# A change to a kernel

A Trainium2 kernel in raw Bass. Each change is traced through the code before it is run; then its result is given, and at the end why.

## The inputs

From the reference program:

~~~python
kernel_name = 'mk_gnn_preln_d4_gnn_r8_1de7f8'
~~~

The reference program's inputs, by name, type and shape:

~~~text
x: float32 [1250, 1024]
src: int32 [20000]
dst: int32 [20000]
edge_type_8: int32 [20000]
edge_weight: float32 [20000]
L0_gnn_bias: float32 [1024]
L1_gnn_W_self0: float32 [1024, 1024]
L1_gnn_W_neigh0: float32 [1024, 1024]
L1_gnn_b0: float32 [1024]
L1_gnn_W_self1: float32 [1024, 1024]
L1_gnn_W_neigh1: float32 [1024, 1024]
L1_gnn_b1: float32 [1024]
L2_gnn_W: float32 [1024, 1024]
L2_gnn_b: float32 [1024]
L3_gnn_weight: float32 [8, 1024, 1024]
L3_gnn_root: float32 [1024, 1024]
L3_gnn_bias: float32 [1024]
L3_gnn_w_gate: float32 [2048, 1024]
L3_gnn_b_gate: float32 [1024]
~~~

## The kernel

This version passes the check below. Parts that the changes do not touch are left out, as marked.

~~~python
import concourse.bass as bass
from concourse import mybir
from contextlib import ExitStack
FP32 = mybir.dt.float32
F32R = mybir.dt.float32r
BF16 = mybir.dt.bfloat16
I32 = mybir.dt.int32
ALU = mybir.AluOpType
ACT = mybir.ActivationFunctionType
P = 128
NODES = 1250
FEATURES = 1024
EDGES = 20000
RELATIONS = 8
HALF = FEATURES // 2
KT = HALF // P
TILES = -(-NODES // P)
ROWS = [min(P, NODES - P * n) for n in range(TILES)]
PADDED = TILES * P
CHUNKS = [(0, 4), (4, 7), (7, 10)]
WIDTH = [sum(ROWS[a:b]) for a, b in CHUNKS]
START = [P * a for a, _ in CHUNKS]
GROUPS = 2 * TILES
FRONTS = KT * len(CHUNKS)
EDGE_ROWS = 125
EDGE_COLS = EDGES // EDGE_ROWS
QUADS = EDGE_COLS // 4
TABLES = 2
SPARE = 4 * P
ZERO_PIECES = 10 * RELATIONS
# ... lines 31 to 36 stand in the diff
SOURCES = [("x", 0, True, True), ("x", 1, False, True),
           ("x1", 0, True, True), ("x1", 1, False, True), ("x1", 0, False, True),
           ("g", 0, True, False), ("g", 1, False, False),
# ... lines 40 to 43 left out
STEPS = [(False, 0, "edge", 0), (False, 1, "edge", 1),
# ... lines 45 to 47 left out
         (False, 9, "root", 0)] + [(True, 9, "rel", 0)] * RELATIONS + [
         (False, 10, "root", 1)] + [(True, 10, "rel", 1)] * RELATIONS + [
# ... lines 50 to 53 left out
EPOCHS = [(1, "add", "x1", "x", "b0", True), (5, "relu", "g", None, "b10", False),
          (9, "add", "x2", "x1", "b11", True), (11, "relu_add", "x3", "x2", "b2", True),
          (29, "none", "u", None, "b3", False), (LAST, "gate", "out", "x3", "bg", False)]
EPOCH_END = {e[0]: n for n, e in enumerate(EPOCHS)}
LAST_USE = [max(s for s, t in enumerate(STEPS) if t[1] == v) for v in range(len(SOURCES))]
# ... lines 59 to 74 stand in the diff
          root, b3, gate, bg, out):
    def dram(name, shape):
        return nc.dram_tensor(name, shape, FP32, kind="Internal").ap()
    wtab = [dram(f"wtab{j}", (NW + SPARE, 1)) for j in range(TABLES)]
    atab = dram("atab", (NA + SPARE, 1))
    rtab = dram("rtab", (RELATIONS * NA + SPARE, 1))
    rows_of = {"x": x, "out": out}
    for name in ("x1", "x2", "x3", "g", "u"):
        rows_of[name] = dram(name, (NODES, FEATURES))
    weights = {"self0": self0, "neigh0": neigh0, "self1": self1, "neigh1": neigh1, "gcn": gcn,
               "root": root, "gate": gate, "rel": rel.rearrange("r k o -> (r k) o")}
    bias = {"b0": b0, "b10": b10, "b11": b11, "b2": b2, "b3": b3, "bg": bg}
# ... lines 87 to 90 left out
    with ctx:
# ... lines 92 to 94 left out
        def place(name, shape, dt, at=None):
            size = 2 if dt == BF16 else 4
            for d in shape[1:]:
                size *= d
            if at is None:
                at = top[0]
                top[0] = -(-(at + size) // 32) * 32
                assert top[0] <= base + 212768, (name, top[0] - base)
            return nc.alloc_sbuf_tensor_at(name, shape, dt, offset=at)
        def sem(name):
            return ctx.enter_context(nc.semaphore(name))
        h_hi = place("h_hi", [P, TILES, HALF], F32R)
        h_lo = place("h_lo", [P, TILES, HALF], F32R)
        pt_hi_at = top[0]
        pt_hi = [place(f"pt_hi{i}", [P, KT, WIDTH[i]], F32R) for i in range(2)]
        pt_lo = [place(f"pt_lo{i}", [P, KT, WIDTH[i]], F32R) for i in range(2)]
        w_raw_at = top[0]
# ... lines 112 to 114 left out
        acc = place("acc", [P, TILES, FEATURES], FP32)
        counts_at = top[0]
        a_chunk = [place(f"a_chunk{i}", [P, TILES, WIDTH[i]], F32R) for i in range(2)]
        rows = place("rows", [P, 2, FEATURES], FP32)
# ... lines 119 to 122 left out
        cnt_r = place("cnt_r", [P, EDGE_COLS], FP32)
        idx_slot = place("idx_slot", [P, 2, 4], I32)
        val_slot = place("val_slot", [P, 2, 4], FP32)
        moments = place("moments", [P, TILES, 2], FP32)
        partial = place("partial", [P, 2, 2, 6], FP32)
        std = place("std", [P, TILES], FP32)
        scale = place("scale", [P, TILES], FP32)
        shift = place("shift", [P, TILES], FP32)
        deg_inv = place("deg_inv", [P, TILES], FP32)
        deg_std = place("deg_std", [P, TILES], FP32)
# ... lines 133 to 138 stand in the diff
        def prep(name, shape, dt):
            size = 2 if dt == BF16 else 4
            for d in shape[1:]:
                size *= d
            t = place(name, shape, dt, at[0])
            at[0] += -(-size // 32) * 32
            return t
        same = prep("same", [P, 2, 4, 4 * P], BF16)
        before = prep("before", [P, 2, 4, P], BF16)
# ... lines 148 to 154 left out
        tot = prep("tot", [P, 2, 4, 2], FP32)
        own = prep("own", [P, 2, 4, 2], FP32)
        by_type = prep("by_type", [P, 2, 4, 2 * RELATIONS], FP32)
# ... lines 158 to 169 stand in the diff
        dst_lo = prep("dst_lo", [P, EDGE_COLS], FP32)
# ... lines 171 to 177 stand in the diff
        zeros = prep("zeros", [P, NODES], FP32)
        assert at[0] <= counts_at + TILES * (WIDTH[0] + WIDTH[1]) * 4
        at[0] = -(-(base) // 32) * 32
# ... lines 181 to 188 left out
        banks = [ctx.enter_context(nc.psum_tensor(f"bank{i}", [P, 512], FP32)) for i in range(8)]
        front_bank, dense_bank, deg_bank = banks[0:3], banks[3:7], banks[7]
# ... lines 191 to 199 left out
        zeroed = {name: sem(f"zeroed_{name}") for name in "war"}
# ... lines 201 to 207 left out
        added = {"w": [sem(f"added_w{j}") for j in range(TABLES)],
                 "a": [sem("added_a")], "r": [sem("added_r")]}
        in_loaded = [sem(f"in_loaded{i}") for i in range(WSUM)]
# ... lines 211 to 220 left out
        acc_done = sem("acc_done")
        hot_ready = sem("hot_ready")
        hot_used = sem("hot_used")
        degrees_ready = sem("degrees_ready")
        deg_root = sem("deg_root")
# ... lines 226 to 228 left out
        tail_done = sem("tail_done")
        rows_loaded = [sem(f"rows_loaded{i}") for i in range(2)]
        u_loaded = [sem(f"u_loaded{i}") for i in range(2)]
        t_ready = sem("t_ready")
        h_hi_ready = sem("h_hi_ready")
# ... lines 234 to 239 stand in the diff
        def row_free(use):
# ... lines 241 to 252 stand in the diff
            for i, a in enumerate((src, dst, etype)):
                sp.dma_start(edges_i[0:EDGE_ROWS, i, :], a.rearrange("(p t) -> p t", p=EDGE_ROWS)).then_inc(edges_in, 16)
            sp.dma_start(edge_w[0:EDGE_ROWS, :], eweight.rearrange("(p t) -> p t", p=EDGE_ROWS)).then_inc(edges_in, 16)
            sp.wait_ge(consts, 2)
            for name, tabs, n, width in (("w", wtab, NW, FEATURES), ("a", [atab], NA, NODES)):
                for tab in tabs:
                    piece = tab[0:n].rearrange("(p c w) o -> p c (w o)", p=P, w=width)
                    sp.dma_start(piece, zeros[:, None, 0:width].to_broadcast((P, piece.shape[1], width))).then_inc(zeroed[name], 16)
                if name == "w":
# ... lines 262 to 270 stand in the diff
                        sp.wait_ge(w_lo_ready, KT * s)
                    sp.dma_start(w_raw[:, k, :], weights[name][bass.ds(first_row + P * k, P), :]).then_inc(raw_loaded[k], 16)
            def load_in(q, src_ap):
                if q >= WSUM:
                    sp.wait_ge(in_added, q - WSUM + 1)
                sp.dma_start(in_buf[:, q % WSUM, :], src_ap).then_inc(in_loaded[q % WSUM], 16)
            def load_edge_weights(s):
                if s == 0:
                    sp.wait_ge(idx_ready, 2 + QUADS)
                    for j in range(TABLES):
                        sp.wait_ge(added["w"][j], 16 * (1 + 2 * QUADS))
# ... lines 282 to 288 left out
            def load_counts(c, g, tab, first_row, fronts_then=None):
                cols = slice(START[c], START[c] + WIDTH[c])
                region = a_chunk[c % 2][:, :, 0:WIDTH[c]].bitcast(FP32)
                sp.wait_ge(added["r" if tab is rtab2 else "a"][0], 16 * (1 + EDGE_COLS))
                if fronts_then is not None:
                    sp.wait_ge(front_done, fronts_then)
                sp.dma_start(region, tab[bass.ds(first_row, PADDED), cols].rearrange("(n p) d -> p n d", p=P)).then_inc(a_loaded[c % 2], 16)
            def load_row(u, ap, width):
                if u >= 2:
                    sp.wait_ge(*row_free(u - 2))
                sp.dma_start(rows[0:ap.shape[0], u % 2, 0:width], ap).then_inc(rows_loaded[u % 2], 16)
            def source(v):
                name, half, _, _ = SOURCES[v]
                for n in range(TILES):
                    load_row(ROW_AT["source", v, n], rows_of[name][P * n:P * n + ROWS[n], HALF * half:HALF * (half + 1)], HALF)
# ... lines 304 to 329 stand in the diff
                g = G_BEFORE[s]
                if name == "rel":
                    with sp.Fori(0, RELATIONS) as r:
                        fronts_then = [sp.snap(FRONTS * (s + r) + o) for o in (2 * KT - FRONTS, 0, KT)]
                        first = sp.snap(r * PADDED)
                        load_weights(s + r, r * FEATURES + HALF * half, "rel")
                        for c, then in ((1, 0), (0, 1), (2, 2)):
                            load_counts(c, g + r, rtab2, first, fronts_then[then])
                    s += RELATIONS
                else:
# ... lines 340 to 346 stand in the diff
                        sp.wait_ge(front_done, FRONTS * s)
                        load_counts(0, g, atab2, 0)
                    if FIRST_USE[v] == s:
                        if s - 1 in EPOCH_END:
                            epoch_end(EPOCH_END[s - 1])
# ... lines 352 to 355 left out
                    if graph:
                        sp.wait_ge(front_done, FRONTS * s + KT)
                        load_counts(2, g, atab2, 0)
                    s += 1
            e = len(EPOCHS) - 1
            for j in range(TILES + 1):
                if j < TILES:
                    load_row(ROW_AT["rest", e, j], rows_of["x3"][P * j:P * j + ROWS[j], :], FEATURES)
# ... lines 364 to 366 left out
                        sp.wait_ge(w_lo_ready, KT * len(STEPS))
                    sp.dma_start(w_raw[0:ROWS[j], j % 2, :], rows_of["u"][P * j:P * j + ROWS[j], :]).then_inc(u_loaded[j % 2], 16)
                n = j - 1
                if n >= 0:
                    sp.wait_ge(out_ready, n + 1)
                    sp.dma_start(out[P * n:P * n + ROWS[n], :], acc[0:ROWS[n], n, :]).then_inc(stored[n % 2], 16)
            for i in range(2):
                sp.wait_ge(stored[i], 16 * 5 * len(EPOCHS))
        @block.gpsimd
# ... lines 376 to 381 stand in the diff
            pool.iota(spare_i[:, :], pattern=[[P, 4]], base=0, channel_multiplier=1).then_inc(consts, 1)
            pool.iota(iota_i[:, :], pattern=[[1, P]], base=0, channel_multiplier=0).then_inc(consts, 1)
# ... lines 384 to 388 left out
            for name, tabs in (("w", wtab), ("a", [atab]), ("r", [rtab])):
                for tab, link in zip(tabs, added[name]):
                    pool.dma_start(tab[tab.shape[0] - SPARE:].rearrange("(p c) o -> p (c o)", p=P), zeros[:, 0:4]).then_inc(link, 16)
            copied = 0
            for name, idx, val, tabs in (("w", idx_w, wsum, wtab), ("a", idx_a, cnt_a, [atab]),
                                                ("r", idx_r, cnt_r, [rtab])):
                sems, T = added[name], len(tabs)
                zeros_of = 16 * (ZERO_PIECES if name == "r" else T)
                with pool.Fori(0, QUADS // 2) as i:
                    for b in range(2):
# ... lines 399 to 404 left out
                        pool.tensor_copy(val_slot[:, b, :], val[:, bass.ds(4 * q, 4)]).then_inc(slot_ready, 1)
                        pool.wait_ge(zeroed[name], zeros_of)
                        pool.wait_ge(slot_ready, copies)
                        for j in range(4):
                            pool.indirect_dma_start(
                                out=tabs[b % T], out_offset=bass.IndirectOffsetOnAxis(ap=idx_slot[:, b, j:j + 1], axis=0),
                                in_=val_slot[:, b, j:j + 1], in_offset=None, compute_op=ALU.add).then_inc(sems[b % T], 16)
# ... lines 412 to 415 left out
        def _(act):
            def pt_slot_free(s, c):
                value = GROUPS * s + (0, -GROUPS + 2 * CHUNKS[1][1], 2 * CHUNKS[0][1])[c]
                if not isinstance(value, int) or value > 0:
                    act.wait_ge(dense_done, value)
            def split_weights_hi(s, k):
                if isinstance(s, int) and s < 2:
                    act.wait_ge(in_added, WSUM * s + (TABLES - 1) * (k + 1))
                else:
                    act.wait_ge(raw_loaded[k], 16 * (s + 1))
# ... lines 426 to 433 stand in the diff
                            pt_slot_free(s, c)
                        act.wait_ge(front_done, FRONTS * s + unit + 1)
# ... lines 436 to 443 stand in the diff
            def source_tile(v, n, m=None, e=None):
                name, half, from_acc, norm = SOURCES[v]
                r, count = ROWS[n], TILES * v + n + 1
                if from_acc:
                    s_in = acc[0:r, n, 0:HALF]
                    if e == 1:
                        act.wait_ge(tail_done, TILES * TAILS[1] + n + 1)
                    if e == 4:
                        act.wait_ge(acc_done, GROUPS * EPOCHS[4][0] + 2 * (n + 1))
                else:
                    u = ROW_AT["source", v, n]
                    s_in = rows[0:r, u % 2, 0:HALF]
                    act.wait_ge(rows_loaded[u % 2], 16 * (u // 2 + 1))
# ... lines 457 to 461 left out
                if norm:
                    nc.scalar.activation(t, s_in, ACT.Relu, scale=scale[0:r, n:n + 1], bias=shift[0:r, n:n + 1]).then_inc(t_ready, 1)
                else:
                    nc.scalar.activation(t, s_in, ACT.Copy).then_inc(t_ready, 1)
                if v and n == 0:
                    act.wait_ge(front_done, FRONTS * (LAST_USE[v - 1] + 1))
                act.wait_ge(t_ready, count)
                nc.scalar.activation(h_hi[0:r, n, :], t, ACT.Copy).then_inc(h_hi_ready, 1)
            def sources_after(s):
                v = STEPS[s + 1][1]
# ... lines 472 to 483 stand in the diff
                else:
                    for n in range(TILES):
                        source_tile(v, n, None, e)
            def spread(q, b):
                if not isinstance(q, int) or q:
                    act.wait_ge(cast_done, q)
                act.wait_ge(keys_ready, 1)
                for j in range(4):
                    last = nc.scalar.activation(diag[:, b, j, :], ident_f[:, :], ACT.Copy, scale=key[:, bass.ds(4 * q + j, 1)])
                last.then_inc(diag_ready, 1)
            def copy_row(q, b):
                if not isinstance(q, int) or q:
# ... lines 496 to 499 left out
            with act.Fori(0, QUADS // 2 - 1) as i:
                for b in range(2):
                    spread(2 * i + b + 1, 1 - b)
                    copy_row(2 * i + b, b)
            spread(QUADS - 1, 1)
# ... lines 505 to 512 stand in the diff
                    with act.Fori(0, RELATIONS) as r:
# ... lines 514 to 520 stand in the diff
            e = len(EPOCHS) - 1
            for n in range(TILES):
                r, u = ROWS[n], ROW_AT["rest", e, n]
                act.wait_ge(rows_loaded[u % 2], 16 * (u // 2 + 1))
                if n >= 2:
                    act.wait_ge(out_ready, n - 1)
                nc.scalar.activation(w_raw[0:r, 2 + n % 2, :], rows[0:r, u % 2, :], ACT.Relu, scale=scale[0:r, n:n + 1], bias=shift[0:r, n:n + 1])
# ... lines 528 to 530 left out
        def _(pe):
            def mm(o, l, r, start, stop, **kw):
                return nc.tensor.matmul(o, l, r, start=start, stop=stop, **kw)
            def cast(q, b):
# ... lines 535 to 537 left out
                mm(cast_bank[b][:, :], ones_f[:, :], diag[:, b, :, :].rearrange("p j c -> p (j c)"), True, True).then_inc(cast_done, 1)
            def sum_equal(q, b):
# ... lines 540 to 542 left out
                for c in range(4):
                    sums = stat_bank[b][:, COLS * c:COLS * c + COLS]
                    for j in range(4):
                        last = mm(sums, same[:, b, j, P * c:P * c + P],
                                  values[:, bass.ds(COLS * (2 * (4 * q + j) + (1 if j < c else 0)), COLS)], j == 0, j == 3)
                        if j == 0:
                            mm(sums[:, 0:RELATIONS], before[:, b, c, :], values[:, bass.ds(COLS * (2 * (4 * q + c) + 1), RELATIONS)], False, False)
                last.then_inc(stat_done, 1)
            cast(0, 0)
            with pe.Fori(0, QUADS // 2 - 1) as i:
                for b in range(2):
                    cast(2 * i + b + 1, 1 - b)
                    sum_equal(2 * i + b, b)
# ... lines 556 to 571 stand in the diff
                else:
                    pe.wait_ge(a_loaded[c % 2], 16 * (g + 1) if c == 1 else 16 * (2 * g + 1 + c // 2))
            def front(s, c, graph, v, g, with_self=False):
                a, b = CHUNKS[c]
                for f in range(KT):
                    unit = KT * c + f
                    cols = slice(P * f, P * f + P)
                    bank = front_bank[unit % 3]
# ... lines 580 to 583 left out
                    if not isinstance(s, int) or s or unit >= 3:
                        pe.wait_ge(front_lo, FRONTS * s + unit - 2)
                    if graph:
                        for n in range(TILES):
# ... lines 588 to 590 left out
                            last = mm(bank[:, 0:WIDTH[c]], h_lo[0:k, n, cols], counts, False, n == TILES - 1)
                    else:
                        for n in range(a, b):
                            if f == 0:
                                pe.wait_ge(h_ready, TILES * v + n + 1)
                            k, first, second = ROWS[n], P * (n - a) // (2 * P) * 2 * P, (n - a) % 2
                            out, unit_of = bank[:, first:first + 2 * P], ident_wide[0:k, P * (1 - second):P * (3 - second)]
                            mm(out, h_hi[0:k, n, cols], unit_of, second == 0, False)
                            last = mm(out, h_lo[0:k, n, cols], unit_of, False, second == 1 or n == b - 1)
                    last.then_inc(front_done, 1)
            def dense(s, c):
                if c == 0:
                    pe.wait_ge(w_lo_ready, KT * (s + 1))
                pe.wait_ge(front_lo, FRONTS * s + KT * (c + 1))
                for n in range(*CHUNKS[c]):
                    m, o = ROWS[n], P * (n - CHUNKS[c][0])
                    for half in range(2):
                        group = 2 * n + half
                        if not isinstance(s, int) or s or group >= 4:
                            pe.wait_ge(acc_done, GROUPS * s + group - 3)
                        bank = dense_bank[group % 4][0:m, :]
                        cols = slice(512 * half, 512 * half + 512)
                        for f in range(KT):
                            hi, lo = pt_hi[c % 2][:, f, o:o + m], pt_lo[c % 2][:, f, o:o + m]
                            mm(bank, hi, w_hi[:, f, cols], f == 0, False)
# ... lines 616 to 621 stand in the diff
                dense(s, 0)
                front(s, 2, graph, v, g, with_self)
# ... lines 624 to 626 left out
            while s < len(STEPS):
                graph, v, name, half = STEPS[s]
                g = G_BEFORE[s]
                if name == "rel":
                    with pe.Fori(0, RELATIONS) as r:
# ... lines 632 to 637 left out
        def _(dve):
            V = nc.vector
            count = [0]
            def link(ins):
                count[0] += 1
                ins.then_inc(small, 1)
                dve.wait_ge(small, count[0])
# ... lines 645 to 649 left out
            V.memset(deg_std[:, :], 1.0).then_inc(same_ready, 2)
# ... lines 651 to 669 left out
            for name, k, ok in rows_and_masks:
                last = V.tensor_tensor(quads(off[name][:, :]), quads(k[:, :]), spare[name][:, :].unsqueeze(1).to_broadcast((P, QUADS, 4)), ALU.subtract)
# ... lines 672 to 683 left out
            for a in range(2):
                last = V.tensor_copy(by_edge[:, :, a, 2 * RELATIONS:COLS], part[:, :, :].rearrange("p c t -> p t c"))
# ... lines 686 to 691 left out
            last = V.scalar_tensor_tensor(out=dst_tile[:, :], in0=dst_tile[:, :], scalar=float(RELATIONS) / P, in1=type_f, op0=ALU.mult, op1=ALU.add)
            last.then_inc(keys_ready, 1)
            dve.wait_ge(keys_ready, 1)
            def mark(q, b):
# ... lines 696 to 698 left out
                for j in range(4):
                    last = V.tensor_scalar(same[:, b, j, :], key_row[:, b, :], key[:, bass.ds(4 * q + j, 1)], None, ALU.is_equal)
                last.then_inc(equal_done, 1)
                dve.wait_ge(equal_done, q + 1)
                for j in range(4):
                    last = V.tensor_tensor(before[:, b, j, :], same[:, b, j, P * j:P * j + P], below[:, :], ALU.mult)
                last.then_inc(same_ready, 1)
            def take_sums(q, b):
                cols = bass.ds(4 * q, 4)
# ... lines 708 to 710 left out
                V.tensor_tensor(by_type[:, b, :, :], sums[:, :, 0:2 * RELATIONS], types, ALU.mult).then_inc(sum_step, 1)
# ... lines 712 to 714 left out
                V.tensor_reduce(own[:, b, :, :], by_type[:, b, :, :].rearrange("p j (a c) -> p j a c", a=2), mybir.AxisListType.X, ALU.add).then_inc(sum_step, 1)
                dve.wait_ge(sum_step, 2 * q + 2)
                for m, (name, count_of) in enumerate((("w", tot), ("a", tot), ("r", own))):
                    last = V.scalar_tensor_tensor(out=idx_f[:, b, m, :], in0=count_of[:, b, :, 0], scalar=0.5, in1=off[name][:, cols],
                                                  op0=ALU.is_lt, op1=ALU.mult)
                last.then_inc(row_done, 1)
                V.tensor_copy(cnt_a[:, cols], tot[:, b, :, 1])
                V.tensor_copy(cnt_r[:, cols], own[:, b, :, 1])
                dve.wait_ge(row_done, q + 1)
# ... lines 724 to 732 stand in the diff
                                           of[:, cols].unsqueeze(2).to_broadcast((P, BATCH, width)), ALU.is_equal)
                last.then_inc(hot_ready, 1)
            def take_degrees():
                dve.wait_ge(hot_used, BATCHES)
                rel = deg_bank[:, 0:RELATIONS * TILES]
                link(V.tensor_reduce(deg_inv[:, :], rel.rearrange("p (n r) -> p n r", r=RELATIONS), mybir.AxisListType.X, ALU.add))
                V.tensor_scalar(rel_inv[:, :], rel, 1.0, None, ALU.max)
                V.tensor_scalar(deg_std[:, :], deg_inv[:, :], 1.0, None, ALU.add).then_inc(degrees_ready, 1)
# ... lines 741 to 750 stand in the diff
                    last = V.bn_stats(partial[0:r, n % 2, i, :], acc[0:r, n, HALF * i:HALF * (i + 1)])
                link(last)
                V.bn_aggr(moments[0:r, n, :], partial[0:r, n % 2, :, :].rearrange("p a b -> p (a b)")).then_inc(moments_ready, 1)
            def take_norm(m, n, e):
                r, c = ROWS[n], slice(n, n + 1)
                dve.wait_ge(std_ready, TILES * m + n + 1)
                link(V.reciprocal(scale[0:r, c], std[0:r, c]))
                if e == 2:
                    link(V.tensor_tensor(scale[0:r, c], scale[0:r, c], dinv[0:r, c], ALU.mult))
                V.scalar_tensor_tensor(out=shift[0:r, c], in0=moments[0:r, n, 0:1], scalar=-1.0, in1=scale[0:r, c],
                                       op0=ALU.mult, op1=ALU.mult).then_inc(norm_ready, 1)
            def source_lo(v, n):
                r = ROWS[n]
                dve.wait_ge(h_hi_ready, TILES * v + n + 1)
                V.tensor_tensor(h_lo[0:r, n, :], t_buf[0:r, n % 2, :], h_hi[0:r, n, :].bitcast(FP32), ALU.subtract).then_inc(h_ready, 1)
            def tail(e, n):
                last, how, _, _, _, _ = EPOCHS[e]
                r = ROWS[n]
                dve.wait_ge(acc_done, GROUPS * last + 2 * (n + 1))
                if how == "relu":
                    V.tensor_scalar(acc[0:r, n, :], acc[0:r, n, :], 0.0, None, ALU.max).then_inc(tail_done, 1)
                    return
# ... lines 773 to 782 stand in the diff
                th, h3, x3, z = w_raw[0:r, n % 2, :], w_raw[0:r, 2 + n % 2, :], rows[0:r, u % 2, :], acc[0:r, n, :]
                dve.wait_ge(gate_act, n + 1)
                link(V.tensor_tensor(th, th, h3, ALU.subtract))
                dve.wait_ge(acc_done, GROUPS * LAST + 2 * (n + 1))
                V.tensor_tensor(h3, h3, x3, ALU.add)
# ... lines 788 to 822 stand in the diff
                    for j in range(TABLES - 1):
                        q = WSUM * s + (TABLES - 1) * k + j
                        dve.wait_ge(in_loaded[q % WSUM], 16 * (q // WSUM + 1))
# ... lines 826 to 828 left out
                        V.tensor_tensor(w_raw[:, k, :], w_raw[:, k, :], in_buf[:, q % WSUM, :], ALU.add).then_inc(in_added, 1)
            def add_self_loops(g, c):
                a, b = CHUNKS[c]
                dve.wait_ge(a_loaded[c % 2], 16 * (g + 1) if c == 1 else 16 * (2 * g + 1 + c // 2))
                for n in range(a, b):
                    w = ROWS[n]
                    block_n = a_chunk[c % 2][0:w, n, P * (n - a):P * (n - a) + w]
                    last = V.tensor_tensor(block_n, block_n.bitcast(FP32), ident[0:w, 0:w].bitcast(FP32), ALU.add)
                last.then_inc(self_added, 1)
            def step(s, graph, name, half, r=None, jobs=None):
                def low_part(unit):
                    c, f = divmod(unit, KT)
                    dve.wait_ge(front_hi, FRONTS * s + unit + 1)
                    V.tensor_tensor(pt_lo[c % 2][:, f, 0:WIDTH[c]], front_bank[unit % 3][:, 0:WIDTH[c]],
                                    pt_hi[c % 2][:, f, 0:WIDTH[c]].bitcast(FP32), ALU.subtract).then_inc(front_lo, 1)
                def add_group(group):
                    n, o = divmod(group, 2)
                    m = ROWS[n]
                    dve.wait_ge(dense_done, GROUPS * s + group + 1)
                    tile = acc[0:m, n, 512 * o:512 * o + 512]
                    bank = dense_bank[group % 4][0:m, :]
                    if graph:
                        by = rel_inv[0:m, bass.ds(RELATIONS * n + r, 1)] if r is not None else (dinv if name == "gcn" else deg_inv)[0:m, n:n + 1]
                        V.scalar_tensor_tensor(out=tile, in0=bank, scalar=by, in1=tile, op0=ALU.mult, op1=ALU.add).then_inc(acc_done, 1)
                    else:
                        V.tensor_tensor(tile, bank, tile, ALU.add).then_inc(acc_done, 1)
# ... lines 855 to 859 left out
                for f in range(KT):
                    low_part(f)
                    dve.wait_ge(w_hi_ready, KT * s + f + 1)
# ... lines 863 to 883 stand in the diff
                    mark(2 * i + b + 1, 1 - b)
                    take_sums(2 * i + b, b)
# ... lines 886 to 889 left out
            for n in range(TILES):
                take_moments(0, n)
                if n:
                    take_norm(0, n - 1, -1)
                if n > 1:
                    source_lo(0, n - 2)
# ... lines 896 to 907 stand in the diff
                if name == "rel":
                    with dve.Fori(0, RELATIONS - 1) as r:
                        step(s + r, graph, name, half, r)
                    s += RELATIONS
# ... lines 912 to 917 stand in the diff
           "L3_gnn_bias", "L3_gnn_w_gate", "L3_gnn_b_gate"]
def kernel(**inputs):
# ... lines 920 to 925 left out
    for name in _INPUTS:
        a = _np.ascontiguousarray(inputs[name])
        arrays[f"in_{name}"] = a
        args.append(nc.dram_tensor(f"in_{name}", a.shape, _mybir.dt.from_np(a.dtype), kind="ExternalInput").ap())
# ... lines 930 to 933 left out
~~~

## The check

Each version is built for the chip and then run in the instruction-level simulator with its race detector on. The run must end, and the outputs must be finite and agree with the reference within bounds. A version can fail by a data race, a semaphore race, a deadlock, NaN or inf, wrong values, a read of memory that it has not written, or a refusal by the build. The simulator fills memory that was never written with NaN and refuses most reads of bytes that still belong to an earlier tile.

## Change 1, to the kernel above

~~~diff
--- before.py
+++ after.py
@@ -31,6 +31,7 @@
 COLS = 2 * RELATIONS + 3
 BATCH = 8
 BATCHES = EDGE_COLS // BATCH
+BATCH_AT = {sg: i for i, sg in enumerate([(2, g) for g in range(1, 13)] + [(3, g) for g in range(BATCHES - 12)])}
 NW = FEATURES * FEATURES
 NA = PADDED * NODES
 EPS = 1e-5
@@ -59,16 +60,21 @@
 FIRST_USE = [min(s for s, t in enumerate(STEPS) if t[1] == v) for v in range(len(SOURCES))]
 FIRST_GRAPH = min(s for s, t in enumerate(STEPS) if t[0])
 MOMENTS = {-1: 0, 0: 1, 2: 2, 3: 3}
-TAILS = {0: 0, 1: 1, 2: 2, 3: 3}
+EARLY = 3
+TAILS = {1: 0, 3: 1}
+ADDS = {0: 0, 2: 1}
 WSUM = KT * (TABLES - 1)
-ZERO_BY_ACT = 4 * FRONTS
+ZERO_FROM = 2
 ROW_USES = []
 for _v, (_, _, _from_acc, _) in enumerate(SOURCES):
     for _e, _ep in enumerate(EPOCHS[:-1]):
-        if FIRST_USE[_v] == _ep[0] + 1 and _ep[3]:
+        if FIRST_USE[_v] == _ep[0] + 1 and _ep[1] == "relu_add":
             ROW_USES += [("rest", _e, n) for n in range(TILES)]
     if not _from_acc:
         ROW_USES += [("source", _v, n) for n in range(TILES)]
+    for _e, _ep in enumerate(EPOCHS):
+        if _ep[1] == "add" and FIRST_USE[_v] == (EPOCHS[_e - 1][0] + 1 if _e else 0):
+            ROW_USES += [("bias", _e, 0)]
 ROW_USES += [("rest", len(EPOCHS) - 1, n) for n in range(TILES)]
 ROW_AT = {u: i for i, u in enumerate(ROW_USES)}
 def build(nc, x, src, dst, etype, eweight, b0, self0, neigh0, b10, self1, neigh1, b11, gcn, b2, rel,
@@ -133,6 +139,7 @@
         dinv = place("dinv", [P, TILES], FP32)
         rel_inv = place("rel_inv", [P, RELATIONS * TILES], FP32)
         eps = place("eps", [P, 1], FP32)
+        few_zeros = place("few_zeros", [P, NODES // 5], FP32)
         in_buf = place("in_buf", [P, WSUM, FEATURES], FP32, counts_at)
         late_at = counts_at + 27200
         at = [counts_at]
@@ -158,12 +165,12 @@
         spare_i = prep("spare_i", [P, 4], I32)
         spare = {name: prep(f"spare_{name}", [P, 4], FP32) for name in "war"}
         idx_f = prep("idx_f", [P, 2, 3, 4], FP32)
-        assert max(at[0], counts_at + WSUM * FEATURES * 4) <= late_at, at[0] - counts_at
+        assert at[0] <= counts_at + WSUM * FEATURES * 4, at[0] - counts_at
         at[0] = late_at
         diag = place("diag", [P, 2, 4, P], FP32, pt_hi_at)
         key_row = place("key_row", [P, 2, 4 * P], FP32, pt_hi_at + 2 * 4 * P * 4)
         values = place("values", [P, EDGE_COLS * 2 * COLS], BF16, w_raw_at)
-        at_late, at[0] = at[0], pt_hi_at + 4 * 4 * P * 4
+        at_late, at[0] = at[0], counts_at + WSUM * FEATURES * 4
         iota_i = prep("iota_i", [P, P], I32)
         iota = prep("iota", [P, P], FP32)
         lo_i = prep("lo_i", [P, EDGE_COLS], I32)
@@ -171,7 +178,7 @@
         dst_tile = prep("dst_tile", [P, EDGE_COLS], FP32)
         hot_lo = prep("hot_lo", [P, 2, BATCH, P], BF16)
         hot_tile = prep("hot_tile", [P, 2, BATCH, RELATIONS * TILES], BF16)
-        assert at[0] <= w_raw_at
+        assert at[0] <= late_at
         at[0] = at_late
         idx_a = prep("idx_a", [P, EDGE_COLS], I32)
         cnt_a = prep("cnt_a", [P, EDGE_COLS], FP32)
@@ -234,6 +241,7 @@
         h_ready = sem("h_ready")
         stored = [sem(f"stored{i}") for i in range(2)]
         acc_set = sem("acc_set")
+        bias_added = sem("bias_added")
         gate_act = sem("gate_act")
         out_ready = sem("out_ready")
         block = ctx.enter_context(nc.Block())
@@ -241,12 +249,14 @@
             kind, which, n = ROW_USES[use]
             if kind == "source":
                 return t_ready, TILES * which + n + 1
+            if kind == "bias":
+                return bias_added, TILES * (ADDS[which] + 1)
             if which == len(EPOCHS) - 1:
                 return out_ready, n + 1
             return tail_done, TILES * TAILS[which] + n + 1
         def zero_piece(eng, i):
-            piece = rtab[i * P * NODES:(i + 1) * P * NODES].rearrange("(p w) o -> p (w o)", p=P)
-            eng.dma_start(piece, zeros[:, :]).then_inc(zeroed["r"], 16)
+            piece = rtab[i * P * NODES:(i + 1) * P * NODES].rearrange("(p c w) o -> p c (w o)", p=P, c=5)
+            eng.dma_start(piece, few_zeros[:, None, :].to_broadcast((P, 5, NODES // 5))).then_inc(zeroed["r"], 16)
         @block.sync
         def _(sp):
             sp.wait_ge(consts, 1)
@@ -262,9 +272,6 @@
                     full = TILES - 1
                     sp.dma_start(acc[:, 0:full, :], x[0:full * P, :].rearrange("(n p) f -> p n f", p=P)).then_inc(x_in, 16)
                     sp.dma_start(acc[0:ROWS[full], full, :], x[full * P:, :]).then_inc(x_in, 16)
-            for i in range(ZERO_PIECES - ZERO_BY_ACT):
-                sp.wait_ge(added["w"][i % 2], 16 * (1 + 4 * (i // 2)))
-                zero_piece(sp, i)
             def load_weights(s, first_row, name):
                 for k in range(KT):
                     if k == 0 and not (isinstance(s, int) and s == 0):
@@ -304,26 +311,32 @@
             def epoch_end(e):
                 last, how, to, rest, _, _ = EPOCHS[e]
                 v = next(v for v in range(len(SOURCES)) if FIRST_USE[v] == last + 1)
-                for j in range(TILES + 2):
-                    if rest and j < TILES:
+                for j in range(TILES + 4):
+                    if how == "relu_add" and j < TILES:
                         load_row(ROW_AT["rest", e, j], rows_of[rest][P * j:P * j + ROWS[j], :], FEATURES)
                     n = j - 1
                     if 0 <= n < TILES:
-                        if how == "none":
+                        if e in TAILS:
+                            sp.wait_ge(tail_done, TILES * TAILS[e] + n + 1)
+                        else:
                             sp.wait_ge(acc_done, GROUPS * last + 2 * (n + 1))
-                        else:
-                            sp.wait_ge(tail_done, TILES * TAILS[e] + n + 1)
                         sp.dma_start(rows_of[to][P * n:P * n + ROWS[n], :], acc[0:ROWS[n], n, :]).then_inc(stored[n % 2], 16)
-                    n = j - 2
+                    n = j - 4
                     if 0 <= n:
                         sp.wait_ge(stored[n % 2], 16 * (5 * e + n // 2 + 1))
                         set_acc(e + 1, v, n)
+                if e + 1 in ADDS:
+                    load_bias(e + 1)
             def set_acc(e, v, n):
                 sp.wait_ge(t_ready, TILES * v + n + 1)
-                b = bias[EPOCHS[e][4]].rearrange("(o f) -> o f", o=1)
-                sp.dma_start(acc[0:ROWS[n], n, :], b.to_broadcast((ROWS[n], FEATURES))).then_inc(acc_set, 16)
-            for n in range(TILES):
-                set_acc(0, 0, n)
+                if e in ADDS:
+                    start = rows_of[EPOCHS[e][3]][P * n:P * n + ROWS[n], :]
+                else:
+                    start = bias[EPOCHS[e][4]].rearrange("(o f) -> o f", o=1).to_broadcast((ROWS[n], FEATURES))
+                sp.dma_start(acc[0:ROWS[n], n, :], start).then_inc(acc_set, 16)
+            def load_bias(e):
+                load_row(ROW_AT["bias", e, 0], bias[EPOCHS[e][4]].rearrange("(o f) -> o f", o=1).to_broadcast((P, FEATURES)), FEATURES)
+            load_bias(0)
             s = 0
             while s < len(STEPS):
                 graph, v, name, half = STEPS[s]
@@ -340,7 +353,7 @@
                     if name != "edge":
                         load_weights(s, HALF * half, name)
                     if s == FIRST_GRAPH:
-                        sp.wait_ge(zeroed["r"], 16 * ZERO_PIECES)
+                        sp.wait_ge(hot_used, BATCHES)
                     if graph:
                         sp.wait_ge(front_done, FRONTS * s - FRONTS + 2 * KT)
                         load_counts(1, g, atab2, 0)
@@ -376,6 +389,7 @@
         def _(pool):
             pool.memset(edges_i[:, :, :], 2000)
             pool.memset(edge_w[:, :], 0.0).then_inc(consts, 1)
+            pool.memset(few_zeros[:, :], 0.0)
             pool.memset(zeros[:, :], 0.0).then_inc(consts, 1)
             pool.memset(ones_f[:, :], 1.0).then_inc(consts, 1)
             pool.memset(eps[:, :], EPS).then_inc(consts, 1)
@@ -426,8 +440,11 @@
                 if not (isinstance(s, int) and s == 0):
                     act.wait_ge(dense_done, GROUPS * s)
                 nc.scalar.activation(w_hi[:, k, :], w_raw[:, k, :], ACT.Copy).then_inc(w_hi_ready, 1)
-            def fronts(s):
+            def fronts(s, early_roots=None):
                 for c in range(3):
+                    if c == 2 and early_roots is not None:
+                        for n in range(EARLY):
+                            root_of_variance(early_roots, n)
                     for f in range(KT):
                         unit = KT * c + f
                         if f == 0:
@@ -436,8 +453,8 @@
                         nc.scalar.activation(pt_hi[c % 2][:, f, 0:WIDTH[c]], front_bank[unit % 3][:, 0:WIDTH[c]], ACT.Copy).then_inc(front_hi, 1)
                         if c == 0:
                             split_weights_hi(s, f)
-                        if isinstance(s, int) and FRONTS * s + unit < ZERO_BY_ACT:
-                            zero_piece(act, ZERO_PIECES - ZERO_BY_ACT + FRONTS * s + unit)
+                        if isinstance(s, int) and 0 <= FRONTS * (s - ZERO_FROM) + unit < ZERO_PIECES:
+                            zero_piece(act, FRONTS * (s - ZERO_FROM) + unit)
             def root_of_variance(m, n):
                 act.wait_ge(moments_ready, TILES * m + n + 1)
                 nc.scalar.activation(std[0:ROWS[n], n:n + 1], moments[0:ROWS[n], n, 1:2], ACT.Sqrt, bias=eps[0:ROWS[n], :]).then_inc(std_ready, 1)
@@ -472,12 +489,13 @@
                 if FIRST_USE[v] != s + 1:
                     return
                 e = EPOCH_END.get(s)
-                boundary(v, e)
-            def boundary(v, e):
+                boundary(v, e, EARLY)
+            def boundary(v, e, early=0):
                 m = MOMENTS.get(e) if e is not None else None
                 if m is not None:
                     for n in range(TILES):
-                        root_of_variance(m, n)
+                        if n >= early:
+                            root_of_variance(m, n)
                         if n:
                             source_tile(v, n - 1, m, e)
                     source_tile(v, TILES - 1, m, e)
@@ -505,8 +523,6 @@
             copy_row(QUADS - 2, 0)
             copy_row(QUADS - 1, 1)
             boundary(0, -1)
-            act.wait_ge(degrees_ready, 1)
-            nc.scalar.activation(deg_std[:, :], deg_std[:, :], ACT.Sqrt).then_inc(deg_root, 1)
             s = 0
             while s < len(STEPS):
                 if STEPS[s][2] == "rel":
@@ -514,7 +530,10 @@
                         fronts(s + r)
                     s += RELATIONS
                 else:
-                    fronts(s)
+                    fronts(s, MOMENTS.get(EPOCH_END.get(s)))
+                    if s == FIRST_GRAPH - 1:
+                        act.wait_ge(degrees_ready, 1)
+                        nc.scalar.activation(deg_std[:, :], deg_std[:, :], ACT.Sqrt).then_inc(deg_root, 1)
                     s += 1
                 if s < len(STEPS):
                     sources_after(s - 1)
@@ -556,16 +575,12 @@
             cast(QUADS - 1, 1)
             sum_equal(QUADS - 2, 0)
             sum_equal(QUADS - 1, 1)
-            def count_batch(batch, b, first, last):
+            def count_batch(batch):
                 pe.wait_ge(hot_ready, batch + 1)
                 for j in range(BATCH):
-                    ins = mm(deg_bank[:, 0:RELATIONS * TILES], hot_lo[:, b, j, :], hot_tile[:, b, j, :], first and j == 0, last and j == BATCH - 1)
+                    ins = mm(deg_bank[:, 0:RELATIONS * TILES], hot_lo[:, batch % 2, j, :], hot_tile[:, batch % 2, j, :],
+                             batch == 0 and j == 0, batch == BATCHES - 1 and j == BATCH - 1)
                 ins.then_inc(hot_used, 1)
-            count_batch(0, 0, True, False)
-            with pe.Fori(0, BATCHES // 2 - 1) as i:
-                count_batch(2 * i + 1, 1, False, False)
-                count_batch(2 * i + 2, 0, False, False)
-            count_batch(BATCHES - 1, 1, False, True)
             def counts_loaded(c, g, with_self=False):
                 if with_self:
                     pe.wait_ge(self_added, 3 * (g - FIRST_SELF) + c + 1)
@@ -616,6 +631,8 @@
                             mm(bank, hi, w_lo[:, f, cols], False, False)
                             last = mm(bank, lo, w_hi[:, f, cols], False, f == KT - 1)
                         last.then_inc(dense_done, 1)
+                        if isinstance(s, int) and (s, group - 2) in BATCH_AT:
+                            count_batch(BATCH_AT[s, group - 2])
             def step(s, graph, v, g, with_self=False):
                 for c in range(2):
                     front(s, c, graph, v, g, with_self)
@@ -724,9 +741,9 @@
                 for m, (name, idx) in enumerate((("w", idx_w), ("a", idx_a), ("r", idx_r))):
                     last = V.tensor_tensor(idx[:, cols], idx_f[:, b, m, :], spare[name][:, :], ALU.add)
                 last.then_inc(idx_ready, 1)
-            def make_hot(batch, b):
-                cols = bass.ds(BATCH * batch, BATCH)
-                if not isinstance(batch, int) or batch > 1:
+            def make_hot(batch):
+                cols, b = slice(BATCH * batch, BATCH * batch + BATCH), batch % 2
+                if batch > 1:
                     dve.wait_ge(hot_used, batch - 1)
                 for out_t, of, width in ((hot_lo, dst_lo, P), (hot_tile, dst_tile, RELATIONS * TILES)):
                     last = V.tensor_tensor(out_t[:, b, :, :], iota[:, 0:width].unsqueeze(1).to_broadcast((P, BATCH, width)),
@@ -741,10 +758,10 @@
                 link(V.tensor_scalar(deg_inv[:, :], deg_inv[:, :], 1.0, None, ALU.max))
                 V.reciprocal(deg_inv[:, :], deg_inv[:, :])
                 V.reciprocal(rel_inv[:, :], rel_inv[:, :])
-                dve.wait_ge(deg_root, 1)
-                link(V.reciprocal(dinv[:, :], deg_std[:, :]))
-            def take_moments(m, n):
+            def take_moments(m, n, e=-1):
                 r = ROWS[n]
+                if e >= 0 and e not in TAILS:
+                    dve.wait_ge(acc_done, GROUPS * EPOCHS[e][0] + 2 * (n + 1))
                 if TILES * m + n >= 2:
                     dve.wait_ge(moments_ready, TILES * m + n - 1)
                 for i in range(2):
@@ -773,10 +790,7 @@
                 u = ROW_AT["rest", e, n]
                 dve.wait_ge(rows_loaded[u % 2], 16 * (u // 2 + 1))
                 rest = rows[0:r, u % 2, :]
-                if how == "add":
-                    V.tensor_tensor(acc[0:r, n, :], acc[0:r, n, :], rest, ALU.add).then_inc(tail_done, 1)
-                else:
-                    V.scalar_tensor_tensor(out=acc[0:r, n, :], in0=acc[0:r, n, :], scalar=0.0, in1=rest, op0=ALU.max, op1=ALU.add).then_inc(tail_done, 1)
+                V.scalar_tensor_tensor(out=acc[0:r, n, :], in0=acc[0:r, n, :], scalar=0.0, in1=rest, op0=ALU.max, op1=ALU.add).then_inc(tail_done, 1)
                 dve.wait_ge(tail_done, TILES * TAILS[e] + n + 1)
             def final(n):
                 r, u = ROWS[n], ROW_AT["rest", len(EPOCHS) - 1, n]
@@ -788,35 +802,30 @@
                 link(V.tensor_tensor(th, th, z, ALU.mult))
                 V.tensor_tensor(z, th, h3, ALU.add).then_inc(out_ready, 1)
             def after_step(s):
-                jobs = [[] for _ in range(13)]
+                jobs = [[] for _ in range(GROUPS + 1)]
                 if s == LAST:
                     for n in range(TILES):
-                        jobs[n if n < 8 else 2 * n - 7].append(lambda n=n: final(n))
+                        jobs[max(9 + n, 2 * n + 2)].append(lambda n=n: final(n))
                     return jobs
                 v = STEPS[s + 1][1]
                 if FIRST_USE[v] != s + 1:
                     return jobs
                 e = EPOCH_END.get(s)
+                if e is None:
+                    for n in range(TILES):
+                        jobs[8 + n].append(lambda n=n: source_lo(v, n))
+                    return jobs
                 for n in range(TILES):
-                    slot = n if n < 8 or e is None else 2 * n - 7
-                    if e is None:
-                        jobs[slot].append(lambda n=n: source_lo(v, n))
-                        continue
-                    if EPOCHS[e][1] != "none":
-                        jobs[slot].append(lambda n=n: tail(e, n))
+                    if e in TAILS:
+                        jobs[2 * n + 2].append(lambda n=n: tail(e, n))
                     if EPOCHS[e][5]:
-                        m = MOMENTS[e]
-                        jobs[slot].append(lambda n=n: take_moments(m, n))
+                        jobs[2 * n + 2].append(lambda n=n: take_moments(MOMENTS[e], n, e))
                         if n:
-                            jobs[slot].append(lambda n=n: take_norm(m, n - 1, e))
-                        if n > 1:
-                            jobs[slot].append(lambda n=n: source_lo(v, n - 2))
-                    elif n:
-                        jobs[slot].append(lambda n=n: source_lo(v, n - 1))
-                if e is not None:
-                    if EPOCHS[e][5]:
-                        jobs[12] += [lambda: take_norm(MOMENTS[e], TILES - 1, e), lambda: source_lo(v, TILES - 2)]
-                    jobs[12].append(lambda: source_lo(v, TILES - 1))
+                            jobs[2 * n + 2].append(lambda n=n: take_norm(MOMENTS[e], n - 1, e))
+                if EPOCHS[e][5]:
+                    jobs[GROUPS].append(lambda: take_norm(MOMENTS[e], TILES - 1, e))
+                for n in range(TILES):
+                    jobs[min(GROUPS, max(9 + n, 2 * n + (6 if EPOCHS[e][5] else 4)))].append(lambda n=n: source_lo(v, n))
                 return jobs
             def add_edge_weights(s):
                 for k in range(KT):
@@ -863,21 +872,38 @@
                     V.tensor_tensor(w_lo[:, f, :], w_raw[:, f, :], w_hi[:, f, :].bitcast(FP32), ALU.subtract).then_inc(w_lo_ready, 1)
                 for f in range(KT):
                     low_part(KT + f)
+                epoch = None
                 if isinstance(s, int) and (s == 0 or s - 1 in EPOCH_END):
                     epoch = 0 if s == 0 else EPOCH_END[s - 1] + 1
-                    dve.wait_ge(acc_set, 16 * TILES * (epoch + 1))
+                    if epoch:
+                        dve.wait_ge(acc_set, 16 * TILES * epoch)
+                    if epoch in ADDS:
+                        u = ROW_AT["bias", epoch, 0]
+                        dve.wait_ge(rows_loaded[u % 2], 16 * (u // 2 + 1))
+                def after_group(group):
+                    if isinstance(s, int) and (s, group) in BATCH_AT:
+                        make_hot(BATCH_AT[s, group])
+                    for job in (jobs[group] if jobs else ()):
+                        job()
+                def add_bias(n):
+                    V.tensor_tensor(acc[0:ROWS[n], n, :], acc[0:ROWS[n], n, :], rows[0:ROWS[n], u % 2, :], ALU.add).then_inc(bias_added, 1)
+                    dve.wait_ge(bias_added, TILES * ADDS[epoch] + n + 1)
                 for group in range(2 * CHUNKS[0][1]):
                     if name == "gcn" and group == 6:
                         add_self_loops(G_BEFORE[s], 2)
+                    if epoch in ADDS:
+                        add_bias(group)
                     add_group(group)
+                    after_group(group)
+                if epoch in ADDS:
+                    for n in range(2 * CHUNKS[0][1], TILES):
+                        add_bias(n)
                 for f in range(KT):
                     low_part(2 * KT + f)
-                for slot, group in enumerate(range(2 * CHUNKS[0][1], GROUPS)):
+                for group in range(2 * CHUNKS[0][1], GROUPS):
                     add_group(group)
-                    for job in (jobs[slot] if jobs else ()):
-                        job()
-                for job in (jobs[12] if jobs else ()):
-                    job()
+                    after_group(group)
+                after_group(GROUPS)
             mark(0, 0)
             with dve.Fori(0, QUADS // 2 - 1) as i:
                 for b in range(2):
@@ -896,12 +922,6 @@
             take_norm(0, TILES - 1, -1)
             source_lo(0, TILES - 2)
             source_lo(0, TILES - 1)
-            make_hot(0, 0)
-            make_hot(1, 1)
-            with dve.Fori(1, BATCHES // 2) as i:
-                for b in range(2):
-                    make_hot(2 * i + b, b)
-            take_degrees()
             s = 0
             while s < len(STEPS):
                 graph, v, name, half = STEPS[s]
@@ -912,6 +932,11 @@
                     step(s - 1, graph, name, half, RELATIONS - 1, after_step(s - 1))
                     continue
                 step(s, graph, name, half, None, after_step(s))
+                if s == FIRST_GRAPH - 1:
+                    take_degrees()
+                if s == FIRST_GRAPH:
+                    dve.wait_ge(deg_root, 1)
+                    link(V.reciprocal(dinv[:, :], deg_std[:, :]))
                 s += 1
 _INPUTS = ["x", "src", "dst", "edge_type_8", "edge_weight", "L0_gnn_bias", "L1_gnn_W_self0", "L1_gnn_W_neigh0", "L1_gnn_b0",
            "L1_gnn_W_self1", "L1_gnn_W_neigh1", "L1_gnn_b1", "L2_gnn_W", "L2_gnn_b", "L3_gnn_weight", "L3_gnn_root",
~~~

### Trace

**Step 1, inventory in diff order.**
- Constants: `BATCH_AT`, `EARLY = 3`, `TAILS = {1: 0, 3: 1}`, `ADDS = {0: 0, 2: 1}`, `ZERO_FROM`; `ROW_USES` drops the "add" rests and gains "bias" uses.
- Space: `few_zeros` is new, the hot buffers move to `counts_at + WSUM * FEATURES * 4`, and two asserts move.
- Semaphore `bias_added`; `row_free` gets a bias case; `zero_piece` reads `few_zeros`.
- Sync: its zero pieces go, `epoch_end` has a longer lag, `set_acc` may load a residual, `load_bias` is new, and the `zeroed["r"]` wait becomes `hot_used`.
- Pool: memset of `few_zeros`.
- Scalar: early square roots, zero pieces in later steps, degree root moved.
- PE: `count_batch` between dense groups on bank 7.
- Vector: `make_hot` in groups, tails reduced, job slots changed, `add_bias`, degrees moved.

**Step 2, space.** Widths are 512, 384 and 354. `in_buf` takes 4*1024*4 = 16384 bytes. After it the printed hot buffers take 512 + 512 + 640 + 640 + 640 + 4096 + 2560 = 9600, ending at 25984, below 27200. For the persistent area, the known large tensors are h 40960, pt 28672, acc 40960, a_chunk 35840 and rows 8192; three weight buffers would add 49152. `few_zeros` adds 1000 bytes, padded to 1024. Lines 112-114 and 119-122 are left out, so no total can be formed. This stays a small build risk.

**Step 3, zeroing.** Is the new piece shape right? A piece is 128*1250 elements, split as p=128, c=5, w=250; `few_zeros` has 250 columns. Eighty pieces cover 8*1280*1250 elements. The guard `0 <= 12*(s - 2) + unit < 80` gives piece 0 at step 2 unit 0, piece 36 at step 5 unit 0 and piece 79 at step 8 unit 7. All 80 are issued before the relation steps, and Pool waits for the full 16*80. The memset of `few_zeros` precedes the one of `zeros`, which increments `consts`; each Q7 core works through its share in order and an instruction completes only when all eight have, so that increment covers both. ACT reaches step 2 only behind work built on those constants.

**Step 4, hot buffers against counts.** `hot_lo` and `hot_tile` overlap `a_chunk0` and `a_chunk1`. The first count load comes at `FIRST_GRAPH`, behind `sp.wait_ge(hot_used, BATCHES)`, which is 20. `BATCH_AT` holds 12 entries at step 2 (groups 1..12) and 8 at step 3 (groups 0..7). PE counts batch 0 after group 3 of step 2, batch 11 after group 14, and batch 19 after group 9 of step 3. Vector makes batch 12 at (3, 0) and needs `hot_used` 11, given by batch 10 at PE group 13 of step 2. No cycle appears. Only the first matmul into bank 7 has start set, and dense groups use banks 3..6, so the interleaving keeps the sums.

**Step 5, degree root.** ACT waits for `degrees_ready` after `fronts(3)`, while Vector gives it after `step(3)`. Would step 3 have jobs waiting on ACT? That needs a source first used at step 4. The sources listed suggest step 4 reuses the second x1 half, but the STEPS lines there are left out. The printed lines show no cycle.

**Step 6, epoch 0 start.** `acc` holds x from `x_in`. `add_bias(0..7)` runs before groups 0..7, then tiles 8 and 9 follow before group 8. Group 7 touches tile 3, already biased. ACT's read of `acc` precedes `h_hi_ready`, `source_lo`, and therefore `add_bias`. Bias is row use 0; use 2 waits `bias_added` 10, which step 0 supplies. For epoch 2 the bias use follows the from-acc g source, matching `load_bias(2)` at the end of `epoch_end(1)`; the next reuse waits for 20.

**Step 7, early roots and jobs.** Before chunk 2, ACT waits for moments 0, 1 and 2, produced after groups 2, 4 and 6. Those groups need no front of chunk 2. `take_norm` of tile 2 comes at group 8 and its root is already early. For tile 3, moments come at group 8, norm at 10 and `source_lo` at 12; ACT can do root 4 from group 10. The last, tile 9, has everything at slot 20, in order moments, norm 8, norm 9, source_lo. No cycle.

**Step 8, the store lag.** The loop is now `for j in range(TILES + 4)`, with stores at `n = j - 1` doing `.then_inc(stored[n % 2], 16)`, and the wait at `n = j - 4`: `sp.wait_ge(stored[n % 2], 16 * (5 * e + n // 2 + 1))`. Does a wait still name one store? For e = 0:
- j=1: store tile 0 on `stored[0]`.
- j=2: store tile 1 on `stored[1]`.
- j=3: store tile 2 on `stored[0]`.
- j=4: store tile 3 on `stored[1]`, then wait `stored[0] >= 16`.

Between the stores of tile 0 and tile 2, sync waits only for `acc_done` 2, 4 and 6, which says nothing of store completion. Both DMAs can be in flight on `stored[0]`. The Trainium skill's DMA page says that engines finish independently, each giving its own +1, and that a wait with two DMAs in flight on one semaphore can pass before the first has landed. Sixteen can be, for example, 12 from tile 0 and 4 from tile 2.

The old order was store 0 at j=1, store 1 and wait for 0 at j=2, and store 2 only at j=3, so each parity had one store in flight.

**Step 9, what closes it?** `set_acc` also waits `t_ready`, but that concerns ACT's read, not the store. After the ambiguous wait it writes `acc[:, 0, :]`, the tile that store 0 reads. In a middle trip, j=8 stores tile 7 then waits `stored[0] >= 48` for tile 4, with tile 6's store already issued. At the last trips, j=12 and j=13 wait for 80 on each parity; those totals are unambiguous. Earlier waits are not, and every epoch end repeats them.

**Step 10, residual source.** `set_acc(2, ...)` reads x1 in DRAM, and the full-count waits at the end of epoch 0 cover all ten stores. Later `acc_set` waits use totals of 160 per epoch, with set_acc called for epochs 1..5. These agree.

**Step 11, weighing.** The `stored` waits have lost their single meaning at the first epoch end, on every schedule as far as ordering goes. The reload of `acc` comes behind the same wait. The space total and the hidden STEPS lines are lesser risks. The forecast is a semaphore race on `stored[0]`.

Verdict before the run: it fails with a semaphore race (chance of passing: 7 in 100).

### Result

The version failed with a semaphore race.

~~~text
SemaphoreRace: SP (I-192) waits for semaphore $156 stored0 >= 16, which can be met by SP (I-184) (incremented it to 16) and also by SP (I-188) (incremented it to 32): on hardware the wait may pass after either.
~~~

## Trying a fix

Step 8 found this. I-184 is likely the store of tile 0 and I-188 that of tile 2: both raise `stored0`, and the wait for 16 at j=4 follows both. Five semaphores keep the lag of four and give each store its own count.

~~~diff
--- before.py
+++ after.py
@@ -240,5 +240,5 @@
         h_hi_ready = sem("h_hi_ready")
         h_ready = sem("h_ready")
-        stored = [sem(f"stored{i}") for i in range(2)]
+        stored = [sem(f"stored{i}") for i in range(5)]
         acc_set = sem("acc_set")
         bias_added = sem("bias_added")
@@ -321,8 +321,8 @@
                         else:
                             sp.wait_ge(acc_done, GROUPS * last + 2 * (n + 1))
-                        sp.dma_start(rows_of[to][P * n:P * n + ROWS[n], :], acc[0:ROWS[n], n, :]).then_inc(stored[n % 2], 16)
+                        sp.dma_start(rows_of[to][P * n:P * n + ROWS[n], :], acc[0:ROWS[n], n, :]).then_inc(stored[n % 5], 16)
                     n = j - 4
                     if 0 <= n:
-                        sp.wait_ge(stored[n % 2], 16 * (5 * e + n // 2 + 1))
+                        sp.wait_ge(stored[n % 5], 16 * (2 * e + n // 5 + 1))
                         set_acc(e + 1, v, n)
                 if e + 1 in ADDS:
@@ -383,7 +383,7 @@
                 if n >= 0:
                     sp.wait_ge(out_ready, n + 1)
-                    sp.dma_start(out[P * n:P * n + ROWS[n], :], acc[0:ROWS[n], n, :]).then_inc(stored[n % 2], 16)
-            for i in range(2):
-                sp.wait_ge(stored[i], 16 * 5 * len(EPOCHS))
+                    sp.dma_start(out[P * n:P * n + ROWS[n], :], acc[0:ROWS[n], n, :]).then_inc(stored[n % 5], 16)
+            for i in range(5):
+                sp.wait_ge(stored[i], 16 * 2 * len(EPOCHS))
         @block.gpsimd
         def _(pool):
~~~

Tile n is waited for at j=n+4, and tile n+5 reuses its semaphore at j=n+6. Each semaphore gains two stores per epoch, so the bases 2*e and the last total of 192 agree. Three more semaphores are a small build risk. The remaining risk is a second fault in the early roots, the new job slots or the moved hot buffers, or a left-out use of `stored`. Chance of passing: 80 in 100.

The patched version passed the check.

The run confirms that one count per store in flight ends the race; the patched version was not run on a chip. The patch cures the fault: the `n = j - 4` lag and the rest of the change stay, at the price of three more semaphores. The stores to `out` needed only matching totals, since they are waited for only at the end. No hunk was tested alone.

## Why change 1 failed

The Trainium skill's DMA page decides it: the engines of a DMA finish independently and each posts its own +1, so two DMAs in flight on one semaphore can mix their counts to 16. Before the change, tile 0 was waited for at j=2 and tile 2 was stored at j=3.

On a chip (not run) the wait could pass before the store of `acc` tile 0 has landed.

The trace in hindsight. The forecast was right. Step 8 decided it, with the store and wait order run by hand; step 9 added what is overwritten and correctly found the last two waits, for 80, unambiguous.

Step 8 is false where it says sync "waits only for `acc_done` 2, 4 and 6". For e = 0, `last` is 1 and GROUPS is 20, so the values are 22, 24 and 26, and 22 comes before store 0. The finding does not depend on it.

Step 2 formed no total and step 5 guessed at x1 reuse, both for want of left-out lines. The patched version keeps the layout and schedule of steps 2 to 7, so those doubts are settled for the check, not for a chip.

To carry over. When a change lengthens the lag between DMAs and the waits on them, recount how many DMAs can be in flight per semaphore at each wait; with a rotating set, the next DMA on tile n's semaphore must be ordered after the wait for tile n, or after the increments which that wait counts. A wait for the total of all the DMAs issued on a semaphore, as at the end here, leaves no increment uncounted.
